# A change to a kernel

A Trainium2 kernel in raw Bass. Each change is traced through the code before it is run; then its result is given, and at the end why.

## The inputs

From the reference program:

~~~python
kernel_name = 'mk_cond_resid_d2_seqx_r2_2fd003'
_drawn_inputs = setup_inputs
def setup_inputs(seed: int=0):
    np.random.seed(seed)
    _w = jnp.asarray
    def _rec_inputs():
        import jax
        import jax.numpy as jnp
        _rk = jax.random.key(seed)
        x = -7.109e-05 + 0.9999 * jax.random.normal(jax.random.fold_in(_rk, 1), (128, 128, 2048), jnp.float32)
        _lenS = 128 - jax.random.randint(jax.random.fold_in(_rk, 7), (128,), 0, max(1, 128 // 4) + 1, jnp.int32)
        _lenS2 = 128 - jax.random.randint(jax.random.fold_in(_rk, 8), (128,), 0, max(1, 128 // 4) + 1, jnp.int32)
        itok_B_0_15 = jax.random.randint(jax.random.fold_in(_rk, 11), (128,), 0, 16, jnp.int32)
        itok_B_0_31 = jax.random.randint(jax.random.fold_in(_rk, 12), (128,), 0, 32, jnp.int32)
        return (x, itok_B_0_15, itok_B_0_31)
    x, itok_B_0_15, itok_B_0_31 = _rec_inputs()
    def _L0_cond_setup():
        import jax, jax.numpy as jnp
        import numpy as np
        NUM_CONDITIONS = 16
        IN_CH = 128
        OUT_CH = 128
        B = 64
        T = 2048
        key = jax.random.key(seed)
        k_x, k_w, k_c = jax.random.split(key, 3)
        x = jax.random.normal(k_x, (B, IN_CH, T), dtype=jnp.float32)
        bound = float(np.sqrt(6.0 / IN_CH))
        weights = jax.random.uniform(k_w, (NUM_CONDITIONS, IN_CH, OUT_CH), dtype=jnp.float32, minval=-bound, maxval=bound)
        condition = jax.random.randint(k_c, (B,), 0, NUM_CONDITIONS, dtype=jnp.int64)
        return {'x': x, 'weights': weights, 'condition': condition}
    _L0_cond_all = _L0_cond_setup()
    _L0_cond_in = {k: v for k, v in _L0_cond_all.items() if k in ('weights',)}
    del _L0_cond_all
    def _L1_cond_setup():
        import jax, jax.numpy as jnp
        import numpy as np
        S, C, D = (32, 128, 128)
        B, T = (64, 2048)
        key = jax.random.key(seed)
        k_x, k_w, k_s = jax.random.split(key, 3)
        x = jax.random.normal(k_x, (B, C, T), dtype=jnp.float32)
        subjects = jax.random.randint(k_s, (B,), 0, S, dtype=jnp.int64)
        std = float(np.sqrt(2.0 / (C + D)))
        weights = jax.random.normal(k_w, (S, C, D), dtype=jnp.float32) * std * (1.0 / np.sqrt(C))
        biases = jnp.zeros((S, 1, D), dtype=jnp.float32)
        return {'x': x, 'subjects': subjects, 'weights': weights, 'biases': biases}
    _L1_cond_all = _L1_cond_setup()
    _L1_cond_in = {k: v for k, v in _L1_cond_all.items() if k in ('weights', 'biases')}
    del _L1_cond_all
    return {'x': x, 'itok_B_0_15': itok_B_0_15, 'itok_B_0_31': itok_B_0_31, 'L0_cond_weights': _L0_cond_in['weights'], 'L1_cond_weights': _L1_cond_in['weights'], 'L1_cond_biases': _L1_cond_in['biases']}
def setup_inputs(seed=0):
    import zlib
    import numpy as np
    out = dict(_drawn_inputs(seed))
    spreads = {'L1_cond_biases': (0.0, 0.1)}
    factors = {}
    for name, (base, spread) in spreads.items():
        noise = np.random.default_rng([zlib.crc32(name.encode()), seed]).standard_normal(out[name].shape)
        drawn = base * np.exp(spread * noise) if base else spread * noise
        out[name] = jnp.asarray(drawn.astype(out[name].dtype))
    for name, factor in factors.items():
        out[name] = (out[name] * factor).astype(out[name].dtype)
    return out
~~~

## The kernel

This version passes the check below.

~~~python
import concourse.bass as bass
from concourse import mybir
from contextlib import ExitStack
def conditioned_residual_kernel(
    nc: bass.Bass,
    x: bass.AP,
    conds: bass.AP,
    w0T: bass.AP,
    w1: bass.AP,
    bias1: bass.AP,
    out: bass.AP,
):
    fp32 = mybir.dt.float32
    int32 = mybir.dt.int32
    ALU = mybir.AluOpType
    ACT = mybir.ActivationFunctionType
    POOL = mybir.EngineType.Pool
    B, C, T = x.shape
    S0, S1 = w0T.shape[1], w1.shape[1]
    HC = C // 2
    CHUNK = 512
    HALF = T // 2
    SLOTS = 8
    PAIRS = B // 2
    TURNS = PAIRS // SLOTS
    LOAD = 16
    x_pairs = x.rearrange("(q k) (i u) t -> q (k i) (u t)", k=2, u=2)
    out_pairs = out.rearrange("(q k) (i u) t -> q (k i) (u t)", k=2, u=2)
    AWAY, AWAYS = 4, 32
    even_rows, odd_rows = out_pairs[PAIRS - 1, 0:HC, :], out_pairs[PAIRS - 1, HC:2 * HC, :]
    high_rows = odd_rows.rearrange("(r h e) f -> h e r f", r=4, h=2)
    mid_rows = even_rows[40:64, :].rearrange("(r h e) f -> h e r f", r=4, h=2)
    low_rows = even_rows[16:32, :].rearrange("(r e) f -> e r f", r=4)
    low_more = even_rows[32:40, :].rearrange("(e j) f -> j e f", j=2)
    away_rows = out[B - 2, 0:AWAYS, :]
    def even_order(to, of):
        def rows(a, b, pattern, **sizes):
            return of[:, 0, 2 * a:2 * b].rearrange(f"p ({pattern} u) -> p u {' '.join(sorted(pattern.split()))}", u=2, **sizes)
        to = to.rearrange("p u (h e r) -> p u h e r", h=2, e=8)
        yield to[:, :, 0, 0:AWAY, :], rows(16, 32, "r e", r=4)
        yield to[:, :, 1, 0:AWAY, 0:2], rows(32, 40, "e j", j=2)
        yield to[:, :, 1, 0:AWAY, 2:4], rows(0, 8, "e j", j=2)
        yield to[:, :, :, AWAY, :], rows(8, 16, "h r", h=2)
        for h in range(2):
            yield to[:, :, h, AWAY + 1:8, :], rows(40, 64, "r h e", r=4, h=2)[:, :, :, h, :]
    ctx = ExitStack()
    with ctx:
        def sb(name, shape, dt=fp32):
            return ctx.enter_context(nc.sbuf_tensor(name, shape, dt))
        def pb(name, shape):
            return ctx.enter_context(nc.psum_tensor(name, shape, fp32))
        def sem(name):
            return ctx.enter_context(nc.semaphore(name))
        cond_sb = sb("cond_sb", [1, 2, B], int32)
        cond_rep = sb("cond_rep", [S1, B], int32)
        row = sb("row", [S1, B], int32)
        onehot = sb("onehot", [S1, B])
        w0T_sb = sb("w0T_sb", [C, S0, C])
        w1_sb = sb("w1_sb", [C, S1, C])
        bias_sb = sb("bias_sb", [C, S1])
        biasT = sb("biasT", [S1, 2, HC])
        bias_of = sb("bias_of", [C, B])
        biasT_even = sb("biasT_even", [S1, 2, HC])
        biasT_odd = sb("biasT_odd", [S1, 2, HC])
        biasT_away = sb("biasT_away", [S1, AWAYS])
        bias_last = sb("bias_last", [C, 2, 2])
        bias_away = sb("bias_away", [AWAYS, 2])
        last = sb("last", [C, 2 * T])
        spare = sb("spare", [C, T])
        aside = sb("aside", [5, 2, 32], int32)
        ident = sb("ident", [C, C])
        map0T = sb("map0T", [C, 2, 2, 2, HC])
        map1 = sb("map1", [C, 2, 2, 2, HC])
        both = sb("both", [C, 2, 2, 2, C])
        both_away = sb("both_away", [HC, 2, AWAYS])
        xt = sb("xt", [C, SLOTS, 2 * T])
        acc0 = pb("acc0", [C, T])
        acc1 = pb("acc1", [C, T])
        CB = T - CHUNK
        cond_loaded = sem("cond_loaded")
        rep_loaded = sem("rep_loaded")
        w0_loaded = sem("w0_loaded")
        w1_loaded = sem("w1_loaded")
        bias_loaded = sem("bias_loaded")
        zeroed = sem("zeroed")
        ident_ready = sem("ident_ready")
        row_ready = sem("row_ready")
        onehot_ready = sem("onehot_ready")
        turned = sem("turned")
        biasT_ready = sem("biasT_ready")
        picked = sem("picked")
        bias_ready = sem("bias_ready")
        maps_ready = [sem(f"maps_ready{s}") for s in range(SLOTS)]
        combined = sem("combined")
        both_ready = [sem(f"both_ready{s}") for s in range(SLOTS)]
        lo_done0 = sem("lo_done0")
        lo_done1 = sem("lo_done1")
        hi_done0 = sem("hi_done0")
        hi_done1 = sem("hi_done1")
        lo_out = [sem(f"lo_out{s}") for s in range(SLOTS)]
        hi_out = [sem(f"hi_out{s}") for s in range(SLOTS)]
        x_loaded = [sem(f"x_loaded{q}") for q in range(SLOTS)]
        stored = [sem(f"stored{q}") for q in range(SLOTS)]
        picked_last = sem("picked_last")
        picked_away = sem("picked_away")
        bias_last_ready = sem("bias_last_ready")
        bias_away_ready = sem("bias_away_ready")
        away_done = [sem(f"away_done{a}") for a in range(2)]
        last_stored = sem("last_stored")
        last_stored_pool = sem("last_stored_pool")
        away_out = [sem(f"away_out{a}") for a in range(2)]
        w0T_v = w0T_sb[:, :, :].rearrange("p s (i u) -> p s u i", u=2)
        w1_v = w1_sb[:, :, :].rearrange("p s (i u) -> p s u i", u=2)
        ident_v = ident[:, :].rearrange("p (i u) -> p u i", u=2)
        block = ctx.enter_context(nc.Block())
        @block.sync
        def _(sp):
            sp.dma_start(w0T_sb[:, :, :], w0T).then_inc(w0_loaded, LOAD)
            sp.dma_start(w1_sb[:, :, :], w1).then_inc(w1_loaded, LOAD)
            for q in range(PAIRS):
                slot = q % SLOTS
                if q >= SLOTS:
                    sp.wait_ge(stored[slot], LOAD * (q // SLOTS))
                sp.dma_start(xt[:, slot, :], x_pairs[q, :, :]).then_inc(x_loaded[slot], LOAD)
        @block.gpsimd
        def _(pool):
            nc.gpsimd.memset(ident[:, :], 0.0).then_inc(zeroed, 1)
            nc.gpsimd.iota(row[:, :], [[0, B]], base=0, channel_multiplier=1).then_inc(row_ready, 1)
            pool.wait_ge(zeroed, 1)
            nc.gpsimd.affine_select(out=ident[:, :], in_=ident[:, :], compare_op=ALU.not_equal, fill=1.0, base=0,
                                    pattern=[[-1, C]], channel_multiplier=1).then_inc(ident_ready, 1)
            pool.wait_ge(ident_ready, 1)
            pool.wait_ge(cond_loaded, LOAD)
            pool.wait_ge(w0_loaded, LOAD)
            pool.wait_ge(w1_loaded, LOAD)
            GROUP = 16
            for b in range(B):
                if b % GROUP == 0:
                    _, i0 = nc.values_load_multi_w_load_instructions(
                        cond_sb[0:1, 0, b:b + GROUP], engines=[POOL], min_val=0, max_val=S0 - 1,
                        skip_runtime_bounds_check_because="conditions index the maps")
                    _, i1 = nc.values_load_multi_w_load_instructions(
                        cond_sb[0:1, 1, b:b + GROUP], engines=[POOL], min_val=0, max_val=S1 - 1,
                        skip_runtime_bounds_check_because="conditions index the maps")
                q, k = b // 2, b % 2
                if q >= 2 and k == 0:
                    pool.wait_ge(combined, q - 1)
                added = nc.gpsimd.tensor_tensor(map0T[:, q % 2, :, k, :], w0T_v[:, bass.ds(i0[b % GROUP], 1), :, :], ident_v, ALU.add)
                if b == B - 1:
                    added.then_inc(maps_ready[0], 1)
                if b == B - 2:
                    for (to, of), (_, one) in zip(even_order(map1[:, 1, 0, :, :], w1_sb[:, bass.ds(i1[b % GROUP], 1), :]),
                                                  even_order(map1[:, 1, 0, :, :], ident[:, :].rearrange("p (z c) -> p z c", z=1))):
                        nc.gpsimd.tensor_tensor(to, of, one, ALU.add)
                elif b == B - 1:
                    added = nc.gpsimd.tensor_tensor(
                        map1[:, 1, 1, :, :].rearrange("p u (s r) -> p u r s", r=4),
                        w1_sb[:, bass.ds(i1[b % GROUP], 1), :].rearrange("p z (r s u) -> p z u r s", r=4, u=2),
                        ident[:, :].rearrange("p (r s u) -> p u r s", r=4, u=2), ALU.add)
                else:
                    added = nc.gpsimd.tensor_tensor(map1[:, q % 2, k, :, :], w1_v[:, bass.ds(i1[b % GROUP], 1), :, :], ident_v, ALU.add)
                if k == 1:
                    added.then_inc(maps_ready[q % SLOTS], 1)
            for h in range(2):
                nc.gpsimd.dma_start(aside[:, :, h * 16:(h + 1) * 16],
                                    row[0:5, 0:64].rearrange("p (a b) -> p a b", a=2)[:, :, 0:16]).then_inc(last_stored_pool, LOAD)
                if h == 0:
                    pool.wait_ge(hi_out[SLOTS - 1], 2 * TURNS + 2)
                at = 32 * h
                nc.gpsimd.dma_start(mid_rows[h, :, :, :],
                                    last[at + 4 * AWAY + 4:at + 32, :]).then_inc(last_stored_pool, LOAD)
                nc.gpsimd.dma_start(high_rows[h, :, :, :],
                                    last[HC + at:HC + at + 32, :]).then_inc(last_stored_pool, LOAD)
        @block.tensor
        def _(pe):
            pe.wait_ge(bias_loaded, LOAD)
            pe.wait_ge(ident_ready, 1)
            nc.tensor.matmul(acc0[0:S1, 0:C], bias_sb[:, :], ident[:, :], start=True, stop=True).then_inc(turned, 1)
            pe.wait_ge(onehot_ready, 1)
            pe.wait_ge(biasT_ready, 1)
            nc.tensor.matmul(acc1[:, 0:B], biasT[:, :, :], onehot[:, :], start=True, stop=True).then_inc(picked, 1)
            nc.tensor.matmul(acc0[:, CHUNK:CHUNK + 2], biasT_even[:, :, :], onehot[:, B - 2:B], start=True, stop=True)
            nc.tensor.matmul(acc0[:, CHUNK + 2:CHUNK + 4], biasT_odd[:, :, :], onehot[:, B - 2:B], start=True, stop=True).then_inc(picked_last, 1)
            nc.tensor.matmul(acc1[0:AWAYS, CHUNK:CHUNK + 2], biasT_away[:, :], onehot[:, B - 2:B], start=True, stop=True).then_inc(picked_away, 1)
            def combine(slot):
                for u in range(2):
                    last = nc.tensor.matmul(acc1[:, CB + u * 2 * C:CB + (u + 1) * 2 * C],
                                            map0T[:, slot % 2, u, :, :], map1[:, slot % 2, :, :, :], start=True, stop=True)
                last.then_inc(combined, 1)
            def term(acc, k, u, buf, slot, j):
                return nc.tensor.matmul(acc[:, j * CHUNK:(j + 1) * CHUNK], both[k * HC:(k + 1) * HC, buf, u, k, :],
                                        xt[k * HC:(k + 1) * HC, slot, u * T + j * CHUNK:u * T + (j + 1) * CHUNK],
                                        start=u == 0, stop=u == 1)
            def pair(slot, outs, next_count, loads):
                buf = slot % 2
                prev, next = (slot - 1) % SLOTS, (slot + 1) % SLOTS
                pe.wait_ge(x_loaded[slot], loads)
                term(acc0, 0, 0, buf, slot, 0)
                term(acc1, 1, 0, buf, slot, 0)
                term(acc0, 0, 1, buf, slot, 0)
                term(acc1, 1, 1, buf, slot, 0)
                term(acc0, 0, 0, buf, slot, 1)
                pe.wait_ge(maps_ready[next], next_count)
                term(acc1, 1, 0, buf, slot, 1)
                term(acc0, 0, 1, buf, slot, 1).then_inc(lo_done0, 1)
                term(acc1, 1, 1, buf, slot, 1).then_inc(lo_done1, 1)
                pe.wait_ge(hi_out[prev], outs)
                combine(next)
                term(acc0, 0, 0, buf, slot, 2)
                term(acc1, 1, 0, buf, slot, 2)
                term(acc0, 0, 1, buf, slot, 2)
                term(acc1, 1, 1, buf, slot, 2)
                term(acc0, 0, 0, buf, slot, 3)
                pe.wait_ge(both_ready[next], next_count)
                term(acc1, 1, 0, buf, slot, 3)
                term(acc0, 0, 1, buf, slot, 3).then_inc(hi_done0, 1)
                pe.wait_ge(lo_out[slot], outs)
                term(acc1, 1, 1, buf, slot, 3).then_inc(hi_done1, 1)
            pe.wait_ge(bias_ready, 1)
            pe.wait_ge(bias_last_ready, 1)
            pe.wait_ge(bias_away_ready, 1)
            pe.wait_ge(maps_ready[0], 1)
            combine(0)
            pe.wait_ge(both_ready[0], 1)
            with pe.Fori(1, TURNS + 1) as now:
                for s in range(SLOTS):
                    pair(s, now * 2, now + 1 if s == SLOTS - 1 else now, now * LOAD)
            pe.wait_ge(lo_out[SLOTS - 1], 2 * TURNS)
            for j in range(T // CHUNK):
                acc, at = (acc0, acc1)[j // 2], j % 2 * CHUNK
                for u in range(2):
                    away = nc.tensor.matmul(acc[0:AWAYS, at:at + CHUNK], both_away[:, u, :],
                                            xt[0:HC, SLOTS - 1, u * T + j * CHUNK:u * T + (j + 1) * CHUNK],
                                            start=u == 0, stop=u == 1)
                if j % 2 == 1:
                    away.then_inc(away_done[j // 2], 1)
        @block.vector
        def _(dve):
            dve.wait_ge(row_ready, 1)
            dve.wait_ge(rep_loaded, LOAD)
            nc.vector.tensor_tensor(onehot[:, :], cond_rep[:, :], row[:, :], ALU.is_equal).then_inc(onehot_ready, 1)
            dve.wait_ge(turned, 1)
            nc.vector.tensor_copy(biasT[:, :, :], acc0[0:S1, 0:C].rearrange("s (i u) -> s u i", u=2)).then_inc(hi_out[SLOTS - 1], 2)
            for to, of in even_order(biasT_even[:, :, :], acc0[0:S1, 0:C].rearrange("p (z c) -> p z c", z=1)):
                nc.vector.tensor_copy(to, of)
            nc.vector.tensor_copy(biasT_odd[:, :, :].rearrange("c u (s r) -> c u r s", r=4),
                                  acc0[0:S1, 0:C].rearrange("c (r s u) -> c u r s", u=2, r=4))
            nc.vector.tensor_copy(biasT_away[:, :], acc0[0:S1, 0:AWAYS]).then_inc(biasT_ready, 1)
            dve.wait_ge(picked, 1)
            nc.vector.tensor_copy(bias_of[:, :], acc1[:, 0:B]).then_inc(bias_ready, 1)
            dve.wait_ge(picked_last, 1)
            nc.vector.tensor_copy(bias_last[:, :, :], acc0[:, CHUNK:CHUNK + 4]).then_inc(bias_last_ready, 1)
            dve.wait_ge(picked_away, 1)
            nc.vector.tensor_copy(bias_away[:, :], acc1[0:AWAYS, CHUNK:CHUNK + 2]).then_inc(bias_away_ready, 1)
            dve.wait_ge(bias_ready, 1)
            def even_out(to, bias, a):
                nc.vector.tensor_scalar(to[0:HC, a:a + HALF], acc0[0:HC, a:a + HALF], bias[0:HC, :], None, ALU.add)
                return nc.vector.tensor_scalar(to[0:HC, T + a:T + a + HALF], acc0[HC:C, a:a + HALF], bias[HC:C, :], None, ALU.add)
            for q in range(PAIRS):
                to, bias = xt[:, q % SLOTS, :], bias_of[:, 2 * q:2 * q + 1]
                if q == PAIRS - 1:
                    dve.wait_ge(bias_last_ready, 1)
                    to, bias = last[:, :], bias_last[:, 0, 0:1]
                dve.wait_ge(lo_done0, q + 1)
                even_out(to, bias, 0).then_inc(lo_out[q % SLOTS], 1)
                dve.wait_ge(hi_done0, q + 1)
                even_out(to, bias, HALF).then_inc(hi_out[q % SLOTS], 1)
            dve.wait_ge(bias_away_ready, 1)
            dve.wait_ge(away_done[0], 1)
            nc.vector.tensor_scalar(spare[0:AWAYS, 0:HALF], acc0[0:AWAYS, 0:HALF], bias_away[:, 0:1], None, ALU.add).then_inc(away_out[0], 1)
        @block.scalar
        def _(act):
            act.dma_start(cond_sb[:, :, :], conds).then_inc(cond_loaded, LOAD)
            act.dma_start(bias_sb[:, :], bias1).then_inc(bias_loaded, LOAD)
            act.dma_start(cond_rep[:, :], conds[0:1, 1, :].to_broadcast([S1, B])).then_inc(rep_loaded, LOAD)
            act.wait_ge(bias_ready, 1)
            def copy_maps(q):
                act.wait_ge(combined, q + 1)
                if q == PAIRS - 1:
                    crossed = acc1[:, CB:T].rearrange("p (u k c) -> p u k c", u=2, k=2)
                    for u in range(2):
                        to = both_away[:, u, :].rearrange("p (m n u) -> p m u n", m=2, u=2)
                        of = crossed[0:HC, u, 0, :].rearrange("p (u h e r) -> p u h e r", u=2, h=2, e=8)
                        nc.scalar.activation(to[:, 0, :, :].rearrange("p u (e j) -> p u e j", j=2), of[:, :, 1, 0:AWAY, 2:4], ACT.Identity)
                        copied = nc.scalar.activation(to[:, 1, :, :].rearrange("p u (h r) -> p u h r", h=2), of[:, :, :, AWAY, :], ACT.Identity)
                    copied.then_inc(both_ready[0], 1)
                nc.scalar.activation(both[:, q % 2, :, :, :], acc1[:, CB:T], ACT.Identity).then_inc(both_ready[q % SLOTS], 1)
            def odd_out(to, bias, v, a):
                return nc.scalar.activation(to[HC:C, v * T + a:v * T + a + HALF], acc1[v * HC:(v + 1) * HC, a:a + HALF],
                                            ACT.Identity, bias=bias[v * HC:(v + 1) * HC, :])
            copy_maps(0)
            for q in range(PAIRS):
                to, bias = xt[:, q % SLOTS, :], bias_of[:, 2 * q + 1:2 * q + 2]
                if q == PAIRS - 1:
                    act.wait_ge(bias_last_ready, 1)
                    to, bias = last[:, :], bias_last[:, 1, 1:2]
                act.wait_ge(lo_done1, q + 1)
                odd_out(to, bias, 0, 0)
                if q < PAIRS - 1:
                    copy_maps(q + 1)
                odd_out(to, bias, 1, 0).then_inc(lo_out[q % SLOTS], 1)
                act.wait_ge(hi_done1, q + 1)
                odd_out(to, bias, 0, HALF)
                odd_out(to, bias, 1, HALF).then_inc(hi_out[q % SLOTS], 1)
                act.wait_ge(hi_out[q % SLOTS], 2 * (q // SLOTS + 1) + (2 if q % SLOTS == SLOTS - 1 else 0))
                if q < PAIRS - 1:
                    act.dma_start(out_pairs[q, :, :], to).then_inc(stored[q % SLOTS], LOAD)
            act.dma_start(low_rows, last[0:16, :]).then_inc(last_stored, LOAD)
            for j in range(2):
                act.dma_start(low_more[j, :, :], last[32 + j:48:4, :]).then_inc(last_stored, LOAD)
            act.wait_ge(bias_away_ready, 1)
            act.wait_ge(away_done[1], 1)
            nc.scalar.activation(spare[HC:HC + AWAYS, HALF:T], acc1[0:AWAYS, 0:HALF], ACT.Identity, bias=bias_away[:, 0:1]).then_inc(away_out[1], 1)
            for a in range(2):
                act.wait_ge(away_out[a], 1)
                act.dma_start(away_rows[:, a * HALF:(a + 1) * HALF],
                              spare[a * HC:a * HC + AWAYS, a * HALF:(a + 1) * HALF]).then_inc(last_stored, LOAD)
            for q in range(SLOTS):
                act.wait_ge(stored[q], LOAD * (TURNS if q < SLOTS - 1 else TURNS - 1))
            act.wait_ge(last_stored, 5 * LOAD)
            act.wait_ge(last_stored_pool, 6 * LOAD)
def kernel(x, itok_B_0_15, itok_B_0_31, L0_cond_weights, L1_cond_weights, L1_cond_biases):
    import numpy as _np
    import concourse.bacc as _bacc
    from concourse import mybir as _mybir
    from concourse.bass_utils import run_bass_kernel_spmd as _run
    laid_out = {
        "x": _np.asarray(x),
        "conds": _np.stack([_np.asarray(itok_B_0_15), _np.asarray(itok_B_0_31)])[None],
        "w0T": _np.asarray(L0_cond_weights).transpose(2, 0, 1),
        "w1": _np.asarray(L1_cond_weights).transpose(1, 0, 2),
        "bias1": _np.asarray(L1_cond_biases)[:, 0, :].transpose(1, 0),
    }
    nc = _bacc.Bacc("TRN2", target_bir_lowering=False, num_devices=1)
    arrays, args = {}, []
    for name, a in laid_out.items():
        a = _np.ascontiguousarray(a)
        arrays[f"in_{name}_dram"] = a
        args.append(nc.dram_tensor(f"in_{name}_dram", a.shape, _mybir.dt.from_np(a.dtype), kind="ExternalInput").ap())
    x = arrays["in_x_dram"]
    args.append(nc.dram_tensor("out_0_dram", x.shape, _mybir.dt.from_np(x.dtype), kind="ExternalOutput").ap())
    conditioned_residual_kernel(nc, *args)
    r = _run(nc, [arrays], core_ids=[0])
    return r.results[0]["out_0_dram"]
~~~

## The check

Each version is built for the chip and then run in the instruction-level simulator with its race detector on. The run must end, and the outputs must be finite and agree with the reference within bounds. A version can fail by a data race, a semaphore race, a deadlock, NaN or inf, wrong values, a read of memory that it has not written, or a refusal by the build. The simulator fills memory that was never written with NaN and refuses most reads of bytes that still belong to an earlier tile.

## Change 1, to the kernel above

~~~diff
--- before.py
+++ after.py
@@ -60,6 +60,7 @@
         bias_sb = sb("bias_sb", [C, S1])
         biasT = sb("biasT", [S1, 2, HC])
         bias_of = sb("bias_of", [C, B])
+        bias_now = sb("bias_now", [C, 2 * SLOTS])
         biasT_even = sb("biasT_even", [S1, 2, HC])
         biasT_odd = sb("biasT_odd", [S1, 2, HC])
         biasT_away = sb("biasT_away", [S1, AWAYS])
@@ -93,9 +94,10 @@
         maps_ready = [sem(f"maps_ready{s}") for s in range(SLOTS)]
         combined = sem("combined")
         both_ready = [sem(f"both_ready{s}") for s in range(SLOTS)]
-        lo_done0 = sem("lo_done0")
+        lo_done0 = [sem(f"lo_done0_{s}") for s in range(SLOTS)]
         lo_done1 = sem("lo_done1")
-        hi_done0 = sem("hi_done0")
+        bias_moved = sem("bias_moved")
+        hi_done0 = [sem(f"hi_done0_{s}") for s in range(SLOTS)]
         hi_done1 = sem("hi_done1")
         lo_out = [sem(f"lo_out{s}") for s in range(SLOTS)]
         hi_out = [sem(f"hi_out{s}") for s in range(SLOTS)]
@@ -202,7 +204,7 @@
                 term(acc0, 0, 0, buf, slot, 1)
                 pe.wait_ge(maps_ready[next], next_count)
                 term(acc1, 1, 0, buf, slot, 1)
-                term(acc0, 0, 1, buf, slot, 1).then_inc(lo_done0, 1)
+                term(acc0, 0, 1, buf, slot, 1).then_inc(lo_done0[slot], 1)
                 term(acc1, 1, 1, buf, slot, 1).then_inc(lo_done1, 1)
                 pe.wait_ge(hi_out[prev], outs)
                 combine(next)
@@ -213,7 +215,7 @@
                 term(acc0, 0, 0, buf, slot, 3)
                 pe.wait_ge(both_ready[next], next_count)
                 term(acc1, 1, 0, buf, slot, 3)
-                term(acc0, 0, 1, buf, slot, 3).then_inc(hi_done0, 1)
+                term(acc0, 0, 1, buf, slot, 3).then_inc(hi_done0[slot], 1)
                 pe.wait_ge(lo_out[slot], outs)
                 term(acc1, 1, 1, buf, slot, 3).then_inc(hi_done1, 1)
             pe.wait_ge(bias_ready, 1)
@@ -256,15 +258,21 @@
             def even_out(to, bias, a):
                 nc.vector.tensor_scalar(to[0:HC, a:a + HALF], acc0[0:HC, a:a + HALF], bias[0:HC, :], None, ALU.add)
                 return nc.vector.tensor_scalar(to[0:HC, T + a:T + a + HALF], acc0[HC:C, a:a + HALF], bias[HC:C, :], None, ALU.add)
-            for q in range(PAIRS):
-                to, bias = xt[:, q % SLOTS, :], bias_of[:, 2 * q:2 * q + 1]
-                if q == PAIRS - 1:
-                    dve.wait_ge(bias_last_ready, 1)
-                    to, bias = last[:, :], bias_last[:, 0, 0:1]
-                dve.wait_ge(lo_done0, q + 1)
-                even_out(to, bias, 0).then_inc(lo_out[q % SLOTS], 1)
-                dve.wait_ge(hi_done0, q + 1)
-                even_out(to, bias, HALF).then_inc(hi_out[q % SLOTS], 1)
+            def pair(slot, now, to, bias):
+                dve.wait_ge(lo_done0[slot], now)
+                even_out(to, bias, 0).then_inc(lo_out[slot], 1)
+                dve.wait_ge(hi_done0[slot], now)
+                even_out(to, bias, HALF).then_inc(hi_out[slot], 1)
+            with dve.Fori(1, TURNS) as now:
+                nc.vector.tensor_copy(bias_now[:, :], bias_of[:, bass.ds(now * (2 * SLOTS) - 2 * SLOTS, 2 * SLOTS)]).then_inc(bias_moved, 1)
+                dve.wait_ge(bias_moved, now)
+                for slot in range(SLOTS):
+                    pair(slot, now, xt[:, slot, :], bias_now[:, 2 * slot:2 * slot + 1])
+            for slot in range(SLOTS - 1):
+                q = PAIRS - SLOTS + slot
+                pair(slot, TURNS, xt[:, slot, :], bias_of[:, 2 * q:2 * q + 1])
+            dve.wait_ge(bias_last_ready, 1)
+            pair(SLOTS - 1, TURNS, last[:, :], bias_last[:, 0, 0:1])
             dve.wait_ge(bias_away_ready, 1)
             dve.wait_ge(away_done[0], 1)
             nc.vector.tensor_scalar(spare[0:AWAYS, 0:HALF], acc0[0:AWAYS, 0:HALF], bias_away[:, 0:1], None, ALU.add).then_inc(away_out[0], 1)
~~~

### Trace

1. Hunks in order.
- `bias_now` is added: SBUF, `[C, 2 * SLOTS]` = [128, 16] fp32, 64 bytes per partition.
- `lo_done0` and `hi_done0` turn from one semaphore each into lists of eight. `bias_moved` is new.
- PE's third term of chunk 1 increments `lo_done0[slot]`, and that of chunk 3 increments `hi_done0[slot]`.
- Vector's Python loop over 64 pairs becomes a `Fori(1, TURNS)` of eight slots, then seven unrolled pairs, then the last pair. The loop takes its bias from `bias_now`, the tail from `bias_of` and `bias_last`.

2. Is there room? The large tensors are `xt` at 128 KiB, `w1_sb` and `last` at 16 each, and `w0T_sb` and `spare` at 8 each, 176 KiB in all. The small ones come to about 13 KiB, so the total is near 189 KiB, well under the 208 usable. Semaphores were 76: 18 single ones up to `hi_done1`, 48 in the six lists, and 10 for the tail. They grow by 14 + 1 to 91, against the 256 on the core, of which some are reserved.

3. Do all 64 pairs get served, each with the right bias? B = 128, `PAIRS` = 64, `TURNS` = 8.
- PE's loop `Fori(1, TURNS + 1)` is fed to a wait on `now * LOAD`. The passing result needs its trips to be 1..8, so the end is exclusive and Vector's loop makes trips 1..7.
- Trip 1 copies columns 0..15 of `bias_of`; slot 0 takes column 0, slot 7 takes column 14. The old `2 * q` gives 0 and 14 for q = 0 and 7.
- Trip 4 starts at 4*16 - 16 = 48; slot 3 reads column 54, and q = 27 gave 54.
- Trip 7 starts at 96 and ends at 111; slot 7 reads 110, and q = 55 gave 110.
- The tail has q = 56 + slot for slots 0..6, columns 112..124. The last pair, q = 63, writes `last` with `bias_last[:, 0, 0:1]`, as before.
Every pair appears once, in the old order, and the dynamic slice never leaves the 128 columns.

4. Do the per-slot waits carry the old meaning? Pair q of slot s in turn n is the n-th increment of `lo_done0[s]`, and Vector waits for n.
- q = 0: slot 0 waits for 1.
- q = 8: slot 0 waits for 2. Only q = 0 and q = 8 have incremented by then, so 2 cannot be met early.
- q = 27: `lo_done0[3]` >= 4, where PE increments it in turns 1, 2, 3, 4.
- q = 56..63: the wait is 8, PE's last trip.
The same holds for `hi_done0`. No other reader of these names remains: ACT uses `lo_done1` and `hi_done1`, both unchanged. PE alone increments each one, and its matmuls complete in program order, so no two increments compete for one wait.

5. Can the engines block each other? In pair q PE raises `lo_done0[slot]` before it waits on `hi_out[prev]` and `lo_out[slot]`.
- Slot 0, turn 1: PE waits for `hi_out[7]` >= 2, which the `biasT` copy supplies with its increment of 2.
- Vector then writes the lower halves, raising `lo_out[0]` to 1; ACT supplies the second. PE waits for `lo_out[0]` >= 2 only after `hi_done0[0]` has been raised.
- In turn 8, slot 7, `lo_out[7]` needs 16: eight from each engine, with `last` as target at the end.
`out` counts on `hi_out` are likewise one per pair from Vector. The added wait, `dve.wait_ge(bias_moved, now)`, is met by the copy directly before it, whose own inputs need nothing from PE. There is no cycle.

6. PSUM ordering: does PE overwrite acc0's lower half while Vector reads it? Pair q+1 starts there after the `lo_out[q]` wait at the end of pair q. The upper half is first written behind `pe.wait_ge(hi_out[prev], outs)`. Both semaphores sit on the second `tensor_scalar` of `even_out`, as before, and the Vector queue is strict FIFO. The earlier reader is the first of the two, over rows 0..63.

7. Is `bias_of` written before the loop's copy reads it? Its writer increments `bias_ready`, and `dve.wait_ge(bias_ready, 1)` stands before `even_out` is defined and used. The 128 columns come from `acc1[:, 0:B]`, so no NaN is carried over. ACT also reads `bias_of`, and two readers do not conflict.

8. Does the first `tensor_scalar` read `bias_now` stale? The Trainium skill's page on VectorE says a [P, 1] scalar written by the preceding Vector op is read stale without a semaphore. Here the copy increments `bias_moved` and `dve.wait_ge(bias_moved, now)` follows. Trip 1 needs 1, trip 4 needs 4, trip 7 needs 7, with one increment per trip, so each wait needs the current copy. The next increment is issued after the present wait on the same engine, so it cannot meet it.

9. The reverse direction: does trip n+1's copy overwrite `bias_now` while trip n still reads it?
- The readers of slots 0..6 have completed: their `lo_out` and `hi_out` were waited on by PE before it raised slot 7's `hi_done0`, which Vector waits on.
- Slot 7's lower-half readers raise `lo_out[7]`. PE raises `hi_done0[7]` before its own wait on `lo_out[7]`, so those two are not closed by that path.
- Slot 7's upper-half readers, on column 14, are directly ahead of the copy with no wait.
So four reads are ordered against the overwrite only by the Vector queue. That queue is strict FIFO, and the page says the next op does not start until the pipe has emptied. Its warning concerns written data not yet visible, a read-after-write. Here the older instruction is the reader and must have taken its operand to produce results, while the copy's write comes later still. The values are right. Whether the race detector counts this in-order write-after-read as ordered is the one point not shown by a line; the skill's measured hazards do not include it.

10. Are the new operands legal? `tensor_copy` takes [128, 16] fp32 from SBUF to SBUF with a register offset on the free axis, a multiple of 64 bytes. The scalars are `bias_now[0:64]` and `[64:128]`, with the same start partitions as the old `bias_of` slices. `acc0` is the only PSUM tensor input. `now` is used in waits and in `bass.ds` as an expression, much as PE multiplies its own `now`. The inner function `pair` is local to Vector's block and does not touch PE's.

11. The tail: after the loop, slots 0..6 read `bias_of` and never `bias_now`. The final pair waits for `bias_last_ready`, and the code for `away_done[0]` is unaltered. ACT's store waits still see `hi_out` at 2 per turn, with 2 extra for slot 7.

12. Weighing: counts, indices, the read-after-write and the liveness all close. The riskiest access is the copy into `bias_now` at the start of trips 2..7, behind slot 7's reads; Vector's in-order queue closes it, while `dve.wait_ge(bias_moved, now)` closes the fresh read. The forecast is a pass, with a data race report on that overwrite as the leftover risk.

Verdict before the run: it passes the check (chance of passing: 82 in 100).

### Result

The version failed with a data race.

~~~text
RaceCondition: Single-core race (core 0)
WRITE(bias_now) without proper synchronization with prior op READ(bias_now) which is DVE instruction #45, but this WRITE is only synchronized with DVE instructions through #42.
Prior Instruction I-2917 : DVE TensorScalarPtr wait:S[hi_done0_7]>=R[DVE_DVE___fori_2856_i_snap_2859] out=[dt.float32@xt_set+29696:[[32768, 64], [1, 1024]]] in=[dt.float32@acc0_set+1024:[[2048, 64], [1, 1024]], dt.float32@bias_now_set+14:[[16, 64], [1, 1]]] op0=AluOpType.add reverse0=False op1=AluOpType.bypass reverse1=False apply_transpose=False is_tensor_scalar_addr=False is_scalar_tensor_tensor=False is_tensor_tensor_scan=False negate_second_output=False 
Current Instruction I-2861 : DVE TensorCopy out=[dt.float32@bias_now_set:[[16, 128], [1, 16]]] in=[dt.float32@bias_of_set:R[DVE_tmp_2868][[128, 128], [1, 16]]]  update:S[bias_moved]++1
~~~

## Trying a fix

Step 9 found it. DVE #45 is slot 7's first upper-half `tensor_scalar`, reading `bias_now` column 14; the copy I-2861 is ordered only through #42, slot 6's last. Before overwriting, the copy must wait for slot 7's final read: `hi_out[SLOTS - 1]`, 2 plus 2 per turn, counts it.

~~~diff
--- before.py
+++ after.py
@@ -265,4 +265,5 @@
                 even_out(to, bias, HALF).then_inc(hi_out[slot], 1)
             with dve.Fori(1, TURNS) as now:
+                dve.wait_ge(hi_out[SLOTS - 1], now * 2)
                 nc.vector.tensor_copy(bias_now[:, :], bias_of[:, bass.ds(now * (2 * SLOTS) - 2 * SLOTS, 2 * SLOTS)]).then_inc(bias_moved, 1)
                 dve.wait_ge(bias_moved, now)
~~~

Trip 1 needs 2, which the `biasT` copy supplies. Trip n needs 2n, reached only after both engines finish slot 7 of turn n-1, so #43 to #46 precede the overwrite. ACT's share needs `hi_done1`, whose PE waits ask nothing of the next trip, so no cycle forms. Later increments depend on that trip's outputs and follow the wait. The leftover risk is a second fault hidden behind this first report. Chance of passing: 92 in 100.

The patched version passed the check.

The pass confirms that the added wait cures the fault for the check; the patched version was not run on a chip. The first seven turns are still one rolled loop. The wait counts ACT's share of slot 7 as well as Vector's, more than the overwrite needs, so the copy and Vector's lower-half work of slot 0 now also wait for ACT's last upper half; slot 0's upper half already did, through PE's wait on `hi_out[prev]`. The tail never refills `bias_now`, so it needs no such wait.

## Why change 1 failed

The rule comes from the message: for this checker, queue order alone does not order a Vector write after an earlier Vector read; a semaphore wait or an explicit drain must cover that read. Before the change nothing rewrote `bias_of` in the pair loop.

The Trainium skill's VectorE model holds the copy until every earlier Vector instruction has finished, because its SBUF input starts at partition 0 and the last SBUF input before it, a scalar, starts at partition 64.

On a chip. Only the checker objects to this; by the code and the pages no harm to the result on a chip follows (not run).

The trace in hindsight. Step 12 went wrong. Step 9 had found the exact overwrite, with slot 7's upper-half readers "directly ahead of the copy with no wait"; it settled the values by the strict FIFO queue and left the race detector's view open. Step 12 then took the overwrite as ordered, "Vector's in-order queue closes it", and ranked the race as a leftover. The loop guards the write-to-read direction with `bias_moved`, but for slot 7's reads nothing guarded the reverse until the patched version.

Step 9's appeal to the pipe emptying was also incomplete. The same VectorE page adds that a next op that is not held starts earlier, so the quadrant rule had to be applied. Here it does hold the copy, which supports the values but not the checker.

The deciding counts of steps 3, 4 and 8 hold. In step 2 the small tensors come to nearly 14 KiB, not about 13, which changes nothing.

To carry over. When Vector overwrites a buffer that it also reads, whatever the buffer's size and whether the loop is rolled or unrolled, check the write after the earlier read, across a back edge too, as well as the fresh read. For this checker a semaphore wait, directly or through another engine as for slots 0 to 6, or an explicit drain must cover the last earlier read; queue order alone does not count.
